# A change to a kernel

A Trainium2 kernel in Tile. Each change is traced through the code before it is run; then its result is given, and at the end why.

## The inputs

From the reference program:

~~~python
kernel_name = 'mk_adaln_d1_jaxref_r4_555c22'
~~~

The reference program's inputs, by name, type and shape:

~~~text
L0_attn_x: float32 [4, 512, 512]
L0_attn_Wq: float32 [512, 2048]
L0_attn_bq: float32 [2048]
L0_attn_Wk: float32 [512, 2048]
L0_attn_bk: float32 [2048]
L0_attn_Wv: float32 [512, 2048]
L0_attn_bv: float32 [2048]
L0_attn_Wo: float32 [2048, 512]
L0_attn_bo: float32 [512]
L0_ffn_gate_weight: float32 [8, 512]
L0_ffn_w_gate: float32 [8, 352, 512]
L0_ffn_w_up: float32 [8, 352, 512]
L0_ffn_w_down: float32 [8, 512, 352]
L0_ffn_sw_gate: float32 [704, 512]
L0_ffn_sw_up: float32 [704, 512]
L0_ffn_sw_down: float32 [512, 704]
L0_c: float32 [4, 512]
L0_wmod: float32 [512, 3072]
~~~

## The kernel

This version passes the check below. Parts that the changes do not touch are left out, as marked.

~~~python
from contextlib import ExitStack
import concourse.bass as bass
import concourse.tile as tile
from concourse import mybir
from concourse._compat import with_exitstack
from concourse.masks import make_causal_mask, make_identity
F32 = mybir.dt.float32
AF = mybir.ActivationFunctionType
ALU = mybir.AluOpType
AX = mybir.AxisListType
PSUM = bass.MemoryType.PSUM
P = 128
B, S, D = 4, 512, 512
H, DH = 16, 128
NE, F, NSH = 8, 352, 2
NC = D // P
NTB = S // P
GH = 4
NG = H // GH
HW = S // 2
QT = S // H
FCH = [(0, 128), (128, 128), (256, 96)]
FS = NSH * F
SCH = [(i * P, min(P, FS - i * P)) for i in range(-(-FS // P))]
EW = 2 * NC * F + len(FCH) * D
SW = 2 * NC * FS + len(SCH) * D
EGU = 2 * NC * F
TOPK = 2
CAP = B * S
NT = TOPK * B * S // P + NE - 1
NFILL = 15
NROW = NE * CAP + (NE - 1) * P
I32 = mybir.dt.int32
MASKED = -3.0e38
EPS = 1e-5
SA, CA, GA, SB, CB, GB = range(6)
# ... lines 37 to 55 left out
):
    nc = tc.nc
    qscale = DH**-0.5
    ENG = mybir.EngineType
    const = ctx.enter_context(tc.tile_pool(name="const", bufs=1))
    psum = ctx.enter_context(tc.tile_pool(name="psum", bufs=2, space=PSUM))
    small = ctx.enter_context(tc.tile_pool(name="small", bufs=4))
    work = ctx.enter_context(tc.tile_pool(name="work", bufs=2))
    banks = ExitStack()
    attention = True
    psum2 = banks.enter_context(tc.tile_pool(name="psum2", bufs=1, space=PSUM))
    def bank(tag, name):
        if tag in ("ps", "pt"):
            return psum.tile([P, 512], F32, tag=tag, name=name)
        bufs = {"w": 3, "po": 1}.get(tag) if attention else 2
        return psum2.tile([P, 512], F32, tag=tag, bufs=bufs, name=name)
    ident = const.tile([P, P], F32, name="ident")
    make_identity(nc, ident)
    cmask = const.tile([P, P], F32, name="cmask")
    make_causal_mask(nc, cmask, mask_val=MASKED)
    ones = const.tile([P, P], F32, name="ones")
    nc.gpsimd.memset(ones, 1.0)
    before = const.tile([P, P], F32, name="before")
    nc.gpsimd.affine_select(
        out=before,
        in_=ones,
        compare_op=ALU.is_gt,
        fill=0.0,
        base=0,
        pattern=[[1, P]],
        channel_multiplier=-1,
    )
    rank = const.tile([P, NE], F32, name="rank")
    slot0 = const.tile([P, NE], F32, name="slot0")
    full = const.tile([P, B * NTB], F32, name="full")
    ltri = const.tile([P, NE, NE], F32, name="ltri")
    tileno = const.tile([P, NT], F32, name="tileno")
# ... lines 93 to 101 left out
    nothing = const.tile([P, P], F32, name="nothing")
    nc.gpsimd.memset(nothing, 0.0)
    dram = ctx.enter_context(tc.tile_pool(name="dram", bufs=1, space=bass.MemoryType.DRAM))
    xs = dram.tile([NROW, D], F32, name="xs")
    ys = dram.tile([NT * P, D], F32, name="ys")
    cT = const.tile([P, NC, B], F32, name="cT")
    nc.sync.dma_start(out=cT, in_=cond)
    bqT = const.tile([P, H], F32, name="bqT")
    bkT = const.tile([P, H], F32, name="bkT")
    bvT = const.tile([P, H], F32, name="bvT")
    gwT = const.tile([P, NC, NE], F32, name="gwT")
    mod = const.tile([P, 2, NC, B], F32, name="mod")
    hots = [const.tile([P, B * NTB, NE], F32, name=f"hots_{k}") for k in range(TOPK)]
    cw = [const.tile([P, B * NTB], F32, name=f"cw_{k}") for k in range(TOPK)]
    slots = [const.tile([P, B * NTB], I32, name=f"slots_{k}") for k in range(TOPK)]
    at = const.tile([P, B * NTB, NE], F32, name="at")
    seen = const.tile([P, B * NTB + 1, NE], F32, name="seen")
    nc.gpsimd.memset(seen[:, 0, :], 0.0)
    xr = dram.tile([B - 1, P, NTB * D], F32, name="xr")
    h2 = dram.tile([B, P, NC * S], F32, name="h2")
    xres = {}
    mod_rows = dram.tile([6, B, D], F32, name="mod_rows")
    cs = small.tile([P, NC, B], F32, tag="cs", bufs=1, name="cs")
    nc.scalar.activation(cs, cT, AF.Silu)
    def load_wmod(pool, tag, sec):
        wm = pool.tile([P, NC, D], F32, tag=tag, bufs=2 if tag == "kT" else 1, name=f"wm_{sec}")
        nc.sync.dma_start(
            out=wm,
            in_=wmod[:, sec * D : (sec + 1) * D].rearrange("(c p) n -> p c n", p=P),
        )
        return wm
    def modulate(sec, wm):
        pm = bank("ps", f"pm_{sec}")[:B, :]
        for c in range(NC):
            nc.tensor.matmul(
                pm, lhsT=cs[:, c, :], rhs=wm[:, c, :], start=(c == 0), stop=(c == NC - 1)
            )
        row = work.tile([B, D], F32, tag="gy", name=f"row_{sec}")
        if sec in (CA, CB):
            nc.vector.tensor_scalar_add(row, pm, 1.0)
        elif sec in (SA, SB):
            nc.vector.tensor_copy(row, pm)
        else:
            sgn = work.tile([B, D], F32, tag="gy", name=f"sgn_{sec}")
            nc.vector.tensor_scalar(sgn, pm, 0.0, 2.0, op0=ALU.is_ge, op1=ALU.mult)
            nc.vector.tensor_scalar_mul(row, pm, -1.0)
            nc.vector.tensor_max(row, row, pm)
            nc.vector.tensor_scalar_max(row, row, 0.25)
            nc.vector.tensor_scalar_add(sgn, sgn, -1.0)
            nc.vector.tensor_mul(row, row, sgn)
        if sec in (SA, CA):
            pt = bank("pt", f"pmt_{sec}")
            for c in range(NC):
                nc.tensor.transpose(
                    pt[:, c * B : (c + 1) * B], row[:, c * P : (c + 1) * P], ident[:B, :B]
                )
            nc.vector.tensor_copy(
                mod[:, sec].rearrange("p c b -> p (c b)"), pt[:, : NC * B]
            )
        else:
            nc.sync.dma_start(out=mod_rows[sec], in_=row)
    def spread(dst, sec, b=None):
        if b is None:
            src = mod_rows[sec].unsqueeze(0).to_broadcast([P, B, D])
        else:
            src = mod_rows[sec, b : b + 1, :].to_broadcast([P, D])
        nc.sync.dma_start(out=dst, in_=src)
    right = ExitStack()
    left = ExitStack()
    h2s = {}
    def normed(b, n):
        if n == 1:
            src = xh = late["first"]
        else:
            src = xres[b]
            xh = work.tile([P, NTB, D], F32, tag="xh", bufs=1, name=f"xh_{n}_{b}")
            rows = [
                work.tile([P, D], F32, tag=f"rows{k}", bufs=1, name=f"rows{k}_{b}")
                for k in range(2)
            ]
            spread(rows[0], CB, b)
            spread(rows[1], SB, b)
        mv = small.tile([P, NTB, 2], F32, tag="mv", name=f"mv_{n}_{b}")
        for t in range(NTB):
            st = small.tile([P, 6], F32, tag="st", name=f"st_{n}_{b}_{t}")
            nc.vector.bn_stats(st, src[:, t, :])
            nc.vector.bn_aggr(mv[:, t, :], st)
            if t == 1:
                yield
        rstd = small.tile([P, NTB], F32, tag="rstd", name=f"rstd_{n}_{b}")
        nc.vector.tensor_scalar_add(rstd, mv[:, :, 1], EPS)
        nc.vector.reciprocal(rstd, rstd)
        nc.scalar.activation(rstd, rstd, AF.Sqrt)
        yield
        for t in range(NTB):
            nc.vector.tensor_scalar(
                xh[:, t, :],
                src[:, t, :],
                mv[:, t, 0:1],
                rstd[:, t : t + 1],
                op0=ALU.subtract,
                op1=ALU.mult,
            )
            if n == 2:
                nc.vector.tensor_mul(xh[:, t, :], xh[:, t, :], rows[0])
                nc.gpsimd.tensor_add(xh[:, t, :], xh[:, t, :], rows[1])
            if t == 1:
                yield
        late[b] = xh
    def turned_block(b, n, xh, c):
        pt = bank("pt", f"pln_{n}_{b}_{c}")
        for t in range(NTB):
            nc.tensor.transpose(
                pt[:, t * P : (t + 1) * P], xh[:, t, c * P : (c + 1) * P], ident
            )
        return pt
    def turn(b, c, xh, dst):
        pt = turned_block(b, 1, xh, c)
        kh, c2 = divmod(c, 2)
        dst = dst[:, 2 * kh : 2 * kh + 2, c2, :]
        pt = pt.rearrange("p (s w) -> p s w", s=2)
        scale, shift = mod[:, CA, c, b : b + 1], mod[:, SA, c, b : b + 1]
        if c2 == 0:
            nc.scalar.activation(dst, pt, AF.Identity, bias=shift, scale=scale)
        else:
            nc.vector.tensor_scalar(
                dst, pt, scale, shift, op0=ALU.mult, op1=ALU.add
            )
    def bc(a):
        return a.unsqueeze(2).to_broadcast([P, NTB, NE])
    def route(b, xh):
        def t8(tag):
            return small.tile([P, NTB, NE], F32, tag=tag, bufs=2, name=f"{tag}_{b}")
        def t1(tag):
            return small.tile([P, NTB], F32, tag=tag, bufs=2, name=f"{tag}_{b}")
        sc, red = t8("sc"), t1("red")
        hTs = {}
        def logits(c):
            pl = bank("w" if attention else "po", f"prt_{b}_{c}")[:, : NTB * NE]
            for t in range(NTB):
                nc.tensor.matmul(
# ... lines 243 to 249 left out
            if c == 0:
                nc.vector.tensor_copy(sc, pl)
            else:
                nc.vector.tensor_add(sc, sc, pl)
        for c in range(NC):
            pt = turned_block(b, 2, xh, c)
            if b + 1 < B:
                hTs[c] = work.tile([P, S], F32, tag="gy", name=f"hT_{b}_{c}")
            else:
                hTs[c] = h2s[b][:, c, :]
            nc.scalar.copy(hTs[c], pt)
            if b + 1 < B:
                nc.sync.dma_start(out=h2[b, :, c * S : (c + 1) * S], in_=hTs[c])
            if c > 0:
                logits(c - 1)
            yield
        logits(NC - 1)
        nc.vector.tensor_reduce(red, sc, AX.X, ALU.max)
        nc.vector.tensor_tensor(sc, sc, bc(red), ALU.subtract)
        nc.scalar.activation(sc, sc, AF.Exp)
        nc.vector.tensor_reduce(red, sc, AX.X, ALU.add)
        nc.vector.reciprocal(red, red)
        nc.vector.tensor_tensor(sc, sc, bc(red), ALU.mult)
        blks = slice(b * NTB, (b + 1) * NTB)
        def top(k):
            best, first = t1(f"m{k}"), t1(f"f{k}")
            hot = hots[k][:, blks, :]
            nc.vector.tensor_reduce(best, sc, AX.X, ALU.max)
            nc.vector.tensor_tensor(hot, sc, bc(best), ALU.is_equal)
            nc.vector.tensor_tensor(
                hot, hot, rank.unsqueeze(1).to_broadcast([P, NTB, NE]), ALU.mult
            )
            nc.vector.tensor_reduce(first, hot, AX.X, ALU.max)
            nc.vector.tensor_tensor(hot, hot, bc(first), ALU.is_equal)
            return best, hot
        m1, hot1 = top(0)
        nc.vector.scalar_tensor_tensor(
            sc, hot1, -2.0, sc, op0=ALU.mult, op1=ALU.add
        )
        m2, hot2 = top(1)
        den = t1("den")
        nc.vector.tensor_add(den, m1, m2)
        nc.vector.tensor_scalar_add(den, den, 1e-20)
# ... lines 293 to 295 left out
        yield
        hit = t8("hit")
        nc.vector.tensor_add(hit, hot1, hot2)
        for t in range(NTB):
            k = b * NTB + t
            nc.vector.tensor_add(seen[:, k + 1, :], seen[:, k, :], hit[:, t, :])
        pr = bank("pt", f"prk_{b}")[:, : NTB * NE]
        nc.tensor.matmul(
            pr, lhsT=before, rhs=hit.rearrange("p t e -> p (t e)"), start=True, stop=False
        )
        nc.tensor.matmul(
            pr,
            lhsT=ones,
# ... lines 309 to 312 left out
        nc.vector.tensor_tensor(
            at[:, blks, :],
            pr.rearrange("p (t e) -> p t e", e=NE),
            slot0.unsqueeze(1).to_broadcast([P, NTB, NE]),
            ALU.add,
        )
        for k, hot in ((0, hot1), (1, hot2)):
            mine, slot = t8("mine"), t1("slot")
            nc.vector.tensor_mul(mine, hot, at[:, blks, :])
            nc.vector.tensor_reduce(slot, mine, AX.X, ALU.add)
            nc.vector.tensor_copy(slots[k][:, blks], slot)
            for t in range(NTB):
                sent = nc.gpsimd.indirect_dma_start(
# ... lines 326 to 328 left out
                    ),
                    in_=xh[:, t, :],
                    in_offset=None,
                )
# ... lines 333 to 335 left out
    def plan_tiles(shp):
        def t(tag, *dims, dt=F32):
            return shp.tile([P, *dims], dt, tag=tag, name=tag)
        def over(a, n):
            return a.unsqueeze(1).to_broadcast([P, n, a.shape[1]])
        def each(a, n):
            return a.unsqueeze(2).to_broadcast([P, a.shape[1], n])
        pn = bank("pt", "pn")[:, :NE]
        nc.tensor.matmul(pn, lhsT=ones, rhs=seen[:, B * NTB, :], start=True, stop=True)
        count = t("count", NE)
        nc.vector.tensor_copy(count, pn)
        begun = t("begun", NE, B * NTB)
        nc.vector.tensor_tensor(
            begun, each(count, B * NTB), over(full, NE), ALU.is_gt
        )
        tiles = t("tiles", NE)
        nc.vector.tensor_reduce(tiles, begun, AX.X, ALU.add)
        upto = t("upto", NE, NE)
        nc.vector.tensor_tensor(upto, ltri, over(tiles, NE), ALU.mult)
        ends = t("ends", NE)
        nc.vector.tensor_reduce(ends, upto, AX.X, ALU.add)
        past = t("past", NT, NE)
        nc.vector.tensor_tensor(past, each(tileno, NE), over(ends, NT), ALU.is_ge)
        which = t("which", NT)
        nc.vector.tensor_reduce(which, past, AX.X, ALU.add)
        nc.vector.tensor_scalar_min(which, which, float(NE - 1))
        expert_of = t("expert_of", NT, dt=I32)
        nc.vector.tensor_copy(expert_of, which)
        step = t("step", NE)
        nc.vector.tensor_scalar(
            step, tiles, float(-P), float(CAP), op0=ALU.mult, op1=ALU.add
        )
        nc.vector.tensor_tensor(past, past, over(step, NT), ALU.mult)
        nc.vector.tensor_reduce(which, past, AX.X, ALU.add)
        nc.vector.scalar_tensor_tensor(
            which, tileno, float(P), which, op0=ALU.mult, op1=ALU.add
        )
        row_of = t("row_of", NT, dt=I32)
        nc.vector.tensor_copy(row_of, which)
        move = t("move", NE)
        nc.vector.tensor_sub(move, ends, tiles)
        nc.vector.scalar_tensor_tensor(
            move, move, float(P), slot0, op0=ALU.mult, op1=ALU.subtract
        )
        nc.vector.tensor_add(at, at, over(move, B * NTB))
        rows = []
        for k in range(TOPK):
            mine, row, found = t("mine", B * NTB, NE), t("row", B * NTB), t(f"rows{k}", B * NTB, dt=I32)
            nc.vector.tensor_mul(mine, hots[k], at)
            nc.vector.tensor_reduce(row, mine, AX.X, ALU.add)
            nc.vector.tensor_copy(found, row)
            rows.append(found)
        return expert_of, row_of, rows
    PROD = [(0, 0), (1, 2), (6, 3), (3, 6), (4, 1), (5, 5), (2, 4)]
    def sums_of_a(eng, w):
        eng.tensor_add(w[:, 4], w[:, 2], w[:, 3])
        eng.tensor_sub(w[:, 2], w[:, 0], w[:, 2])
        eng.tensor_sub(w[:, 5], w[:, 4], w[:, 0])
        eng.tensor_sub(w[:, 6], w[:, 1], w[:, 5])
    def sums_of_b(eng, w):
        eng.tensor_sub(w[:, 4], w[:, 3], w[:, 1])
        eng.tensor_sub(w[:, 1], w[:, 1], w[:, 0])
        eng.tensor_sub(w[:, 5], w[:, 3], w[:, 1])
        eng.tensor_sub(w[:, 6], w[:, 5], w[:, 2])
    att = left.enter_context(tc.tile_pool(name="att", bufs=2))
    wts = right.enter_context(tc.tile_pool(name="wts", bufs=2, side="right"))
    def seven(name, n, mm, take):
        def product(k):
            w = bank("w", f"w{k}_{name}")[:, :n]
            mm(k - 1, w)
            return w
        def tmp(k):
            return att.tile(
                [P, n], F32, tag=f"{k}_{n}", bufs=1, name=f"{k}_{name}"
            )
        p1, u2, u3 = (tmp(k) for k in ("p1", "u2", "u3"))
        p5 = tmp("p5") if "p5" in take else None
        take["p1"](p1, product(1))
        yield
        take["11"](product(2), p1)
        yield
        take["u2"](u2, product(6), p1)
        yield
        take["u3"](u3, product(7), u2)
        yield
        w5 = product(5)
        if "p5" in take:
            take["p5"](p5, w5)
        take["22"](p5 if "p5" in take else w5, u3)
        u4 = None
        if "u4" in take:
            u4 = tmp("u4")
            take["u4"](u4, p5 if "p5" in take else w5, u2)
        yield
        take["21"](product(4), u3)
        yield
        take["12"](product(3), *((p5, u2) if u4 is None else (u4,)))
    sbk = const.tile([P, H], F32, name="sbk")
    dbk = const.tile([P, H // 2], F32, name="dbk")
    dbq = const.tile([P, H // 2], F32, name="dbq")
    def load_wq(j):
        w = wts.tile([P, 7, 2, DH], F32, tag="wq", name="wq")
        nc.sync.dma_start(out=w[:, :4].rearrange("p q c n -> p (q c n)"), in_=wq[j])
        sums_of_a(nc.gpsimd, w)
        return w
    def load_wk(i):
        w = wts.tile([P, 7, 2, DH], F32, tag="wk", name="wk")
        nc.sync.dma_start(out=w[:, :4].rearrange("p q c n -> p (q c n)"), in_=wk[i])
        sums_of_a(nc.gpsimd, w)
        return w
    def load_wv(g):
        w = wts.tile([P, 7, 2, 2 * DH], F32, tag="wv", bufs=1, name="wv")
        nc.sync.dma_start(out=w[:, :4].rearrange("p q c n -> p (q c n)"), in_=wv[g])
        sums_of_a(nc.gpsimd, w)
        return w
    def load_wo(b, g):
        w = att.tile([P, 2, 7, HW], F32, tag="wo", bufs=1, name=f"wo_{b}_{g}")
        nc.sync.dma_start(
            out=w[:, :, :4, :].rearrange("p h q n -> p h (q n)"),
            in_=wo[g].rearrange("p (h q) -> p h q", h=2),
        )
        nc.gpsimd.tensor_mul(
            w[:, :, :4, :].rearrange("p h (k s) n -> p h k (s n)", k=2),
            w[:, :, :4, :].rearrange("p h (k s) n -> p h k (s n)", k=2),
            ga_bc[b].unsqueeze(1).unsqueeze(1).to_broadcast([P, 2, 2, D]),
        )
        sums_of_b(nc.gpsimd, w.rearrange("p h q n -> p q h n"))
        return w
    def project_q(b, j, w, qT):
        def mm(i, dst):
            sa, sb_ = PROD[i]
            for c in range(2):
                nc.tensor.matmul(
                    dst,
                    lhsT=w[:, sa, c, :],
                    rhs=h7[b][:, sb_, c, :],
                    start=c == 0,
                    stop=c == 1,
                )
        tokens = qT.rearrange("p (t j) -> p t j", j=H)
        def out(r, s):
            return tokens[:, s * HW : (s + 1) * HW, j + r * (H // 2)]
        bias, d = bqT[:, j : j + 1], dbq[:, j : j + 1]
        yield from seven(
            f"q_{b}_{j}",
            HW,
            mm,
            {
                "p1": lambda o, p: nc.scalar.activation(o, p, AF.Identity, bias=bias),
                "u2": lambda o, p, u: nc.vector.tensor_add(o, p, u),
                "u3": lambda o, p, u: nc.vector.scalar_tensor_tensor(
                    o, p, d, u, op0=ALU.add, op1=ALU.add
                ),
                "22": lambda p, u3: nc.vector.tensor_add(out(1, 1), p, u3),
                "u4": lambda o, p, u2: nc.vector.tensor_add(o, p, u2),
                "21": lambda p, u3: nc.vector.tensor_sub(out(1, 0), u3, p),
                "11": lambda p, p1: nc.vector.tensor_add(out(0, 0), p, p1),
                "12": lambda p, u4: nc.vector.tensor_add(out(0, 1), p, u4),
            },
        )
    def project_k(b, g, ws2, kT):
        def mm(k, dst):
            sa, sb_ = PROD[k]
            for q in range(2):
                for c in range(2):
                    nc.tensor.matmul(
                        dst[:, q * HW : (q + 1) * HW],
                        lhsT=ws2[q][:, sa, c, :],
                        rhs=h7[b][:, sb_, c, :],
                        start=q == 0 and c == 0,
                        stop=q == 1 and c == 1,
                    )
        def out(r, s):
            return kT[:, :, r, s * HW : (s + 1) * HW]
        def by_pair(a):
            return a.rearrange("p (q n) -> p q n", q=2)
        def biased(o, p, biases, scale):
            for q in range(2):
                nc.scalar.activation(
                    o[:, q], p[:, q], AF.Identity, bias=biases[q], scale=scale
                )
        def add(o, p, u, scale=qscale):
            nc.vector.scalar_tensor_tensor(
                o, by_pair(p), scale, by_pair(u), op0=ALU.mult, op1=ALU.add
            )
# ... lines 521 to 523 left out
        def u3(o, p, u):
            biased(by_pair(o), by_pair(p), d, qscale)
            nc.gpsimd.tensor_add(o, o, u)
# ... lines 527 to 539 left out
                "u4": lambda o, p5, u2: nc.gpsimd.tensor_add(o, p5, u2),
# ... lines 541 to 544 left out
    def halves(a):
        return a.rearrange("p (t n) -> p t n", t=2)
    def project_v(b, g, w, v):
        def mm(k, dst):
            sa, sb_ = PROD[k]
            for t2 in range(2):
                for c in range(2):
                    nc.tensor.matmul(
                        dst[:, t2 * HW : (t2 + 1) * HW],
                        lhsT=h7[b][:, sb_, c, t2 * P : (t2 + 1) * P],
                        rhs=w[:, sa, c, :],
                        start=t2 == 0 and c == 0,
                        stop=t2 == 1 and c == 1,
                    )
        def out(r, s):
            return v[:, 2 * s : 2 * s + 2, r * HW : (r + 1) * HW]
# ... lines 561 to 573 left out
                "u4": lambda o, p5, u2: nc.gpsimd.tensor_add(o, p5, u2),
# ... lines 575 to 578 left out
    def project_out(b, g, oSs, w):
        def mm(k, dst):
            sa, sb_ = PROD[k]
            for t2 in range(2):
                for hp in range(2):
                    nc.tensor.matmul(
                        dst[:, t2 * HW : (t2 + 1) * HW],
                        lhsT=oSs[hp][:, sa, t2 * P : (t2 + 1) * P],
                        rhs=w[:, hp, sb_, :],
                        start=t2 == 0 and hp == 0,
                        stop=t2 == 1 and hp == 1,
                    )
        def into(r, s):
            return xres[b][:, 2 * r : 2 * r + 2, s * HW : (s + 1) * HW]
        def add(eng, r, s, *terms):
            for t in terms:
                eng.tensor_add(into(r, s), into(r, s), halves(t))
        def last(p, p5, u2):
            add(nc.vector, 0, 1, p)
            add(nc.gpsimd, 0, 1, p5, u2)
        def less(p, u3):
            nc.vector.tensor_sub(into(1, 0), into(1, 0), halves(p))
            add(nc.gpsimd, 1, 0, u3)
        def first(p, p1):
            add(nc.vector, 0, 0, p)
            add(nc.gpsimd, 0, 0, p1)
        yield from seven(
# ... lines 606 to 608 left out
            {
                "p1": lambda o, p: nc.scalar.copy(o, p),
                "u2": lambda o, p, u: nc.vector.tensor_add(o, p, u),
                "u3": lambda o, p, u: nc.vector.tensor_add(o, p, u),
# ... lines 613 to 619 left out
    QO = [i * (i + 1) // 2 * P for i in range(NTB)]
    KO = [0, 512, 896, 1152]
    def scores(name, u, h, qT, kT, prob):
        rsum = small.tile([P, NTB], F32, tag="rsum", name=f"rsum_{name}")
        for i in range(NTB):
# ... lines 625 to 635 left out
            nmax = small.tile([P, 1], F32, tag="nmax", name=f"nmax_{name}_{i}")
# ... lines 637 to 641 left out
            if i + 1 == NTB:
                nc.vector.reciprocal(rsum, rsum)
                for k in range(NTB):
                    blk = prob[:, QO[k] : QO[k] + (k + 1) * P]
                    nc.scalar.mul(blk, blk, rsum[:, k : k + 1])
            else:
                yield
    def attend(name, u, h, prob, v, oS):
        probT = att.tile([P, 10 * P], F32, tag="probT", bufs=1, name=f"probT_{name}")
        for js in ((0,), (1,), (2, 3)):
            pt = bank("pt", f"ppt_{name}_{js[0]}")
            at = 0
            for j in js:
                for i in range(j, NTB):
                    nc.tensor.transpose(
                        pt[:, at : at + P],
                        prob[:, QO[i] + j * P : QO[i] + (j + 1) * P],
                        ident,
                    )
                    at += P
            dst = probT[:, KO[js[0]] : KO[js[0]] + at]
            if js[0] != 1:
                nc.vector.tensor_copy(dst, pt[:, :at])
            else:
                nc.scalar.copy(dst, pt[:, :at])
            yield
        po = bank("po", f"po_{name}")
        for j in range(NTB):
            nc.tensor.matmul(
                po[:, j * P :],
                lhsT=v()[:, j, u * DH : (u + 1) * DH],
                rhs=probT[:, KO[j] : KO[j] + (NTB - j) * P],
                start=(j == 0),
                stop=(j == NTB - 1),
            )
        nc.scalar.activation(
            oS[:, u % 2 : 4 : 2, :],
            po.rearrange("p (s n) -> p s n", s=2),
            AF.Identity,
            bias=bvT[:, h : h + 1],
        )
        if u % 2 == 1:
            sums_of_a(nc.gpsimd, oS)
    h7, ga_bc, late = {}, {}, {}
    def load_first(b):
        late["first"] = work.tile([P, NTB, D], F32, tag="xh", bufs=1, name=f"xh_1_{b}")
        nc.sync.dma_start(
            out=late["first"], in_=x[b].rearrange("(t p) d -> p t d", p=P)
        )
    def load_x(b):
        xres[b] = work.tile([P, NTB, D], F32, tag="xres", bufs=1, name=f"xres_{b}")
        nc.sync.dma_start(out=xres[b], in_=x[b].rearrange("(t p) d -> p t d", p=P))
    load_first(0)
    wm = load_wmod(att, "v", SA)
    wm2 = load_wmod(att, "kT", CA)
    for dst, src in ((bqT, bq), (bkT, bk), (bvT, bv), (gwT, router)):
        nc.sync.dma_start(out=dst, in_=src)
    wk_t = [load_wk(0), load_wk(1)]
    wq_t = [load_wq(0), load_wq(1)]
    wv_t = [load_wv(0)]
    nc.vector.tensor_scalar_mul(sbk, bkT, qscale)
    nc.vector.tensor_sub(dbk, sbk[:, 1:H:2], sbk[:, 0:H:2])
    nc.vector.tensor_sub(dbq, bqT[:, H // 2 :], bqT[:, : H // 2])
    bo_bc = const.tile([P, D], F32, name="bo_bc")
    def quadrants(b):
        h7[b] = att.tile([P, 7, 2, HW], F32, tag="h7", bufs=1, name=f"h7_{b}")
        for c in range(NC):
            turn(b, c, late["first"], h7[b])
            if c == NC - 1:
                sums_of_b(nc.vector, h7[b])
            else:
                yield
    def with_bias(b):
        ga_bc[b] = att.tile([P, D], F32, tag="ga_bc", bufs=1, name=f"ga_bc_{b}")
        spread(ga_bc[b], GA, b)
        gbo = work.tile([P, D], F32, tag="gy", name=f"gbo_{b}")
        nc.gpsimd.tensor_mul(gbo, bo_bc, ga_bc[b])
        for t in range(NTB):
            nc.gpsimd.tensor_add(xres[b][:, t, :], xres[b][:, t, :], gbo)
    NGB = B * NG
    kTs, vs, oSs, wos, qTs = {}, {}, {}, {}, {}
    def next_k(G):
        b, g = divmod(G, NG)
        kTs[G] = att.tile([P, 2, 2, S], F32, tag="kT", name=f"kT_{b}_{g}")
        yield from project_k(b, g, [wk_t.pop(0), wk_t.pop(0)], kTs[G])
        if G + 1 < NGB:
            wk_t.extend(load_wk(2 * ((g + 1) % NG) + q) for q in range(2))
    def next_q(b, j):
        if j == 0:
            qTs[b] = att.tile([P, H * S], F32, tag="qT", bufs=1, name=f"qT_{b}")
        yield from project_q(b, j, wq_t.pop(0), qTs[b])
        if j + 2 < H // 2 or b + 1 < B:
            wq_t.append(load_wq((j + 2) % (H // 2)))
    def queries(b):
        return in_order(*(next_q(b, j) for j in range(H // 2)))
    def next_v(G):
        b, g = divmod(G, NG)
        vs[G] = att.tile([P, NTB, GH * DH], F32, tag="v", bufs=1, name=f"v_{G}")
        yield from project_v(b, g, wv_t.pop(0), vs[G])
        if G + 1 < NGB:
            wv_t.append(load_wv((g + 1) % NG))
    def next_o(G):
        yield from project_out(*divmod(G, NG), oSs.pop(G), wos.pop(G))
        if (G + 1) % NG:
            wos[G + 1] = load_wo(*divmod(G + 1, NG))
    def first_half(G, u, prob):
        b, g = divmod(G, NG)
        yield from scores(f"{G}_{u}", u, g * GH + u, qTs[b], kTs[G], prob)
    def second_half(G, u, prob):
        if u % 2 == 0:
            oSs.setdefault(G, []).append(
                att.tile([P, 7, HW], F32, tag="oS", name=f"oS_{G}_{u}")
            )
        h = G % NG * GH + u
        yield from attend(f"{G}_{u}", u, h, prob, lambda: vs[G], oSs[G][-1])
    def second_norm(b):
        yield from normed(b, 2)
        nc.sync.dma_start(out=xr[b], in_=xres[b].rearrange("p t d -> p (t d)"))
        yield
        yield from route(b, late[b])
    def by_turns(*gens):
        gens = list(gens)
        while gens:
            for gen in list(gens):
                if next(gen, gens) is gens:
                    gens.remove(gen)
                yield
    def in_order(*gens):
        for gen in gens:
            while next(gen, gens) is not gens:
                yield
            yield
    def steps(gen, n):
        for k in range(n):
            next(gen)
            if k + 1 < n:
                yield
    def weave(main, n, fill, count):
        done = 0
        for k in range(n):
            next(main, None)
            while done * n < count * (k + 1):
                done += 1
                next(fill, None)
    def drain(gen):
        for _ in gen:
            pass
    SEVEN = 7
    with tc.manual_schedule(engines={ENG.PE, ENG.SP}):
        modulate(SA, wm)
        modulate(CA, wm2)
        drain(normed(0, 1))
        drain(quadrants(0))
        drain(next_k(0))
        weave(queries(0), 8 * SEVEN, next_v(0), SEVEN)
        mods = [GA, SB, CB, GB]
        wm = load_wmod(work, "xh", mods[0])
        pending = None
        fill = iter(())
        for G in range(NGB):
            b, g = divmod(G, NG)
            for u in range(GH):
                prob = att.tile([P, 10 * P], F32, tag="prob", name=f"prob_{G}_{u}")
                parts = [first_half(G, u, prob)]
                if pending is not None:
                    parts.append(second_half(*pending))
                pending = (G, u, prob)
                count = 0
                if u == 0:
                    fill = next_k(G + 1) if g == 0 else iter(())
                    count = 2
                elif u == 1 and g > 0:
                    fill = in_order(next_v(G), next_o(G - 1))
                    count = 2 * SEVEN
                elif u == 2 and g == 3 and b + 1 < B:
                    fill = in_order(quadrants(b + 1), next_k(G + 1))
                    count = NC
                elif u == 2 and 0 < g < 3:
                    fill = next_k(G + 1)
                    count = 3
                    if g == 2 and b + 1 < B:
                        fill = by_turns(fill, normed(b + 1, 1))
                        count = 5
                else:
                    count = 4 if g < 3 else SEVEN
                if g == 0 and b > 0:
                    if u == 0:
                        late["second"] = second_norm(b - 1)
                        fill = by_turns(fill, steps(late["second"], 9))
                    count = (4, 4, 5, 3)[u]
                main = by_turns(*parts)
                next(parts[0])
                weave(main, 4 * len(parts), fill, count)
                if u == 3 or (u == 1 and g > 0):
                    drain(fill)
                    fill = iter(())
                if b > 0 and (g, u) == (1, 0):
                    drain(late["second"])
                if g == 3 and u == 3 and b + 1 < B:
                    long = in_order(second_half(*pending), next_o(G), next_v(G + 1))
                    weave(queries(b + 1), 8 * SEVEN, long, 4 + 2 * SEVEN)
                    pending = None
                if mods:
                    modulate(mods[0], wm)
                    if mods.pop(0) == GA:
                        load_x(0)
                        nc.sync.dma_start(out=bo_bc, in_=bo.to_broadcast([P, D]))
                        with_bias(0)
                        wos[0] = load_wo(0, 0)
                    if mods:
                        wm = load_wmod(work, "xh", mods[0])
                if b + 1 < B:
                    if (g, u) == (1, 2):
                        load_first(b + 1)
                if b > 0 and (g, u) == (0, 3):
                    load_x(b)
                    with_bias(b)
                    wos[G] = load_wo(b, 0)
                k, n = GH * G + u - 1, NROW // P // NFILL
                if 0 <= k < NFILL:
                    nc.sync.dma_start(
                        out=xs[k * n * P : (k + 1) * n * P, :].rearrange(
                            "(p n) (c w) -> p (n c) w", p=P, w=P
                        ),
                        in_=nothing.unsqueeze(1).to_broadcast([P, n * NC, P]),
                    )
            if G == NGB - 1:
                right.close()
        shp = right.enter_context(tc.tile_pool(name="shared", bufs=1, side="right"))
        ws = shp.tile([P, 2 * NC * FS], F32, name="ws")
        nc.sync.dma_start(out=ws, in_=wshr[:, : 2 * NC * FS])
        drain(second_half(*pending))
        drain(next_o(NGB - 1))
    left.close()
    banks.close()
    moe = left.enter_context(tc.tile_pool(name="moe", bufs=2, reuse_waits="tile"))
    attention = False
    psum2 = banks.enter_context(tc.tile_pool(name="psum3", bufs=2, space=PSUM))
    gb_bc = moe.tile([P, B, D], F32, tag="gb_bc", bufs=1, name="gb_bc")
    sgu = ws.rearrange("p (w c f) -> p w c f", w=2, c=NC)
    sdn = moe.tile([P, len(SCH), D], F32, tag="sdn", bufs=1, name="sdn")
    def shared_hidden(b, k):
# ... lines 884 to 895 left out
        sg = moe.tile([P, S], F32, tag="sg", name=f"sg_{b}_{k}")
        nc.scalar.activation(sg[:fn, :], pg[:fn, :], AF.Silu)
        hid = moe.tile([P, S], F32, tag="hid", bufs=len(SCH) + 1, name=f"hid_{b}_{k}")
        nc.vector.tensor_mul(hid[:fn, :], sg[:fn, :], pu[:fn, :])
        return hid
    def shared_down(b, hids):
        for t in range(NTB):
# ... lines 903 to 912 left out
            sy = work.tile([P, D], F32, tag="gy", name=f"sy_{bt}")
# ... lines 914 to 917 left out
    wgu = [moe.tile([P, EGU], F32, tag=f"wgu{j}", bufs=1, name=f"wgu{j}") for j in range(2)]
    wdn = [moe.tile([P, EW - EGU], F32, tag=f"wdn{j}", bufs=1, name=f"wdn{j}") for j in range(2)]
    expert = {}
    def other(i):
        if i < 2:
            return {}
        return dict(
            cond=expert[i] != expert[i - 2]
        )
    def load_in(i):
        expert[i] = e = nc.sync.value_load(
            expert_of[0:1, i : i + 1], min_val=0, max_val=NE - 1
        )
        nc.sync.dma_start(
            out=wgu[i % 2],
            in_=wexp[bass.ds(e, 1), :, :EGU].rearrange("o p w -> p (o w)"),
            **other(i),
        )
    def load_rows(i):
        r = nc.sync.value_load(row_of[0:1, i : i + 1], min_val=0, max_val=NROW - P)
        xt = moe.tile([P, D], F32, tag="xt", bufs=3, name=f"xt_{i}")
        nc.sync.dma_start(out=xt, in_=xs[bass.ds(r, P), :])
        return xt
    def load_down(i):
        e = expert[i]
        nc.sync.dma_start(
            out=wdn[i % 2],
            in_=wexp[bass.ds(e, 1), :, EGU:].rearrange("o p w -> p (o w)"),
            **other(i),
        )
    def tile_in(i, xt):
        pt = bank("pt", f"pxt_{i}")
        for c in range(NC):
            nc.tensor.transpose(
                pt[:, c * P : (c + 1) * P], xt[:, c * P : (c + 1) * P], ident
            )
        xT = moe.tile([P, NC, P], F32, tag="xT", name=f"xT_{i}")
        nc.vector.tensor_copy(xT.rearrange("p c s -> p (c s)"), pt)
        return xT
    def tile_hidden(i, xT):
# ... lines 958 to 969 left out
        sg = moe.tile([P, F], F32, tag="tsg", name=f"tsg_{i}")
        nc.scalar.activation(sg, pg[:, :F], AF.Silu)
        ht = moe.tile([P, F], F32, tag="ht", name=f"ht_{i}")
        nc.vector.tensor_mul(ht, sg, pu[:, :F])
        return ht
    def tile_turn(i, ht):
        pt = bank("pt", f"pht_{i}")
        for k, (f0, fn) in enumerate(FCH):
            nc.tensor.transpose(pt[:fn, k * P : (k + 1) * P], ht[:, f0 : f0 + fn], ident)
        hT_t = moe.tile([P, len(FCH), P], F32, tag="hTt", name=f"hTt_{i}")
        nc.vector.tensor_copy(
            hT_t[:, 0:2, :].rearrange("p k s -> p (k s)"), pt[:, : 2 * P]
        )
        nc.scalar.copy(hT_t[:96, 2, :], pt[:96, 2 * P : 3 * P])
        return hT_t
    def tile_down(i, hT_t):
        py = bank("po", f"pyt_{i}")
        for k, (_, fn) in enumerate(FCH):
# ... lines 988 to 994 left out
        yt = moe.tile([P, D], F32, tag="yt", name=f"yt_{i}")
        nc.scalar.copy(yt, py)
        return yt
    def keep(i, yt):
        nc.sync.dma_start(out=ys[i * P : (i + 1) * P, :], in_=yt)
    half = B // 2
    def finish(bt):
        b, t = divmod(bt, NTB)
        nc.sync.dma_start(out=out[b, t * P : (t + 1) * P, :], in_=xres[b][:, t, :])
    y_sb = []
    def fetch(n, bt):
        if not y_sb:
            y_sb.append(work.tile([P, 2, TOPK, D], F32, tag="xh", bufs=1, name="y_sb"))
        y = y_sb[0][:, n % 2]
        for k in range(TOPK):
            nc.gpsimd.indirect_dma_start(
                out=y[:, k, :],
                out_offset=None,
                in_=ys,
                in_offset=bass.IndirectOffsetOnAxis(ap=rows[k][:, bt : bt + 1], axis=0),
            )
    def combine(n, bt):
        b, t = divmod(bt, NTB)
        y1, y2 = (y_sb[0][:, n % 2, k, :] for k in range(TOPK))
        nc.vector.tensor_scalar_mul(y1, y1, cw[0][:, bt : bt + 1])
        nc.vector.scalar_tensor_tensor(
            y2, y2, cw[1][:, bt : bt + 1], y1, op0=ALU.mult, op1=ALU.add
        )
        nc.vector.tensor_mul(y2, y2, gb_bc[:, b, :])
        nc.gpsimd.tensor_add(xres[b][:, t, :], xres[b][:, t, :], y2)
        if b < half:
            finish(bt)
    with tc.manual_schedule(engines={ENG.PE, ENG.DVE, ENG.Activation, ENG.SP}):
        def load_h2(b):
            h2s[b] = moe.tile([P, NC, S], F32, tag="h2", bufs=2, name=f"h2s_{b}")
            nc.sync.dma_start(out=h2s[b].rearrange("p c s -> p (c s)"), in_=h2[b])
        load_h2(0)
        nc.sync.dma_start(
            out=sdn.rearrange("p k d -> p (k d)"), in_=wshr[:, 2 * NC * FS :]
        )
        spread(gb_bc, GB)
        load_h2(1)
        for b in range(B - 1):
            xres[b] = moe.tile([P, NTB, D], F32, tag=f"xr{b}", bufs=1, name=f"xr_{b}")
            nc.sync.dma_start(out=xres[b].rearrange("p t d -> p (t d)"), in_=xr[b])
        steps = [(b, k) for b in range(B) for k in range(len(SCH))]
        first, rest = steps[: len(steps) // 2], steps[len(steps) // 2 :]
        hids = {b: [] for b in range(B)}
        def shared(b, k):
            hids[b].append(shared_hidden(b, k))
            if k == 0 and b % half > 0:
                shared_down(b - 1, hids.pop(b - 1))
        for n, step in enumerate(first):
            shared(*step)
            if n == 0:
                for _ in normed(B - 1, 2):
                    pass
                xh = late[B - 1]
            elif n == 2:
                h2s[B - 1] = moe.tile([P, NC, S], F32, tag="h2b", bufs=1, name="h2s_last")
                routing = route(B - 1, xh)
                next(routing)
            elif 2 < n < 7:
                next(routing)
            elif n == 7:
                next(routing)
                expert_of, row_of, rows = plan_tiles(shp)
                load_h2(2)
            elif n == 8:
                load_in(0)
                load_in(1)
                load_down(0)
                load_down(1)
            elif n == 10:
                xts = {0: load_rows(0), 1: load_rows(1)}
        shared_down(half - 1, hids.pop(half - 1))
        turned = {0: tile_in(0, xts.pop(0))}
        flat, made = {}, {}
        for i in range(NT + 1):
            if i < NT:
                ht = tile_hidden(i, turned.pop(i))
                if i + 2 < NT:
                    load_in(i + 2)
                    xts[i + 2] = load_rows(i + 2)
                if i + 1 < NT:
                    turned[i + 1] = tile_in(i + 1, xts.pop(i + 1))
            if i >= 1:
                yt = tile_down(i - 1, flat.pop(i - 1))
                if i + 1 < NT:
                    load_down(i + 1)
# ... lines 1085 to 1088 left out
        for n, step in enumerate(rest):
            if n == 0:
                fetch(0, order[0])
                fetch(1, order[1])
            elif n <= len(order) // 2:
                for m in (2 * n - 2, 2 * n - 1):
                    combine(m, order[m])
                    if m + 2 < len(order):
                        fetch(m + 2, order[m + 2])
            shared(*step)
        shared_down(B - 1, hids.pop(B - 1))
    banks.close()
    left.close()
    right.close()
def kernel(**inputs):
# ... lines 1104 to 1107 left out
    def per_head(v):
        return v.reshape(H, DH).T
    def by_chunk(w):
        e, k, n = w.shape
        c = -(-k // P)
        full = np.zeros((e, c * P, n), w.dtype)
        full[:, :k] = w
        return full.reshape(e, c, P, n).transpose(0, 2, 1, 3).reshape(e, P, c * n)
    def chunked(w):
        return w.T.reshape(NC, P, w.shape[0]).transpose(1, 0, 2)
    def by_quadrant(w, r):
        n = w.shape[-1]
        w = w.reshape(2, 2, P, 2, r, n)
        return w.transpose(4, 2, 3, 0, 1, 5).reshape(r, P, 8 * n)
# ... lines 1122 to 1124 left out
    given = {
# ... lines 1126 to 1132 left out
        ),
        "wo": wo_h.reshape(NG, 2, 2, DH, 2, HW)
        .transpose(0, 3, 1, 2, 4, 5)
        .reshape(NG, P, 8 * HW),
        "bq": per_head(a["attn_bq"]),
        "bk": per_head(a["attn_bk"]),
        "bv": per_head(a["attn_bv"]),
        "bo": a["attn_bo"].reshape(1, D),
        "cond": chunked(a["c"]),
        "wmod": a["wmod"],
# ... lines 1143 to 1162 left out
    for name, v in given.items():
        v = np.ascontiguousarray(v)
        arrays[f"in_{name}_dram"] = v
        args.append(
            nc.dram_tensor(
# ... lines 1168 to 1170 left out
    args.append(nc.dram_tensor("out_0_dram", (B, S, D), F32, kind="ExternalOutput").ap())
# ... lines 1172 to 1176 left out
~~~

## The check

Each version is built for the chip and then run in the instruction-level simulator with its race detector on. The run must end, and the outputs must be finite and agree with the reference within bounds. A version can fail by a data race, a semaphore race, a deadlock, NaN or inf, wrong values, a read of memory that it has not written, or a refusal by the build. The simulator fills memory that was never written with NaN and refuses most reads of bytes that still belong to an earlier tile. Tile gives a tile its slot at its first write; tiles of one tag take their slots in the order in which the code first writes them, while other ready work may be reordered; a deadlock over slots is found when the kernel is built. The race detector takes semaphore waits and drains, with what follows from them, as order. Queue order serves between TensorE's matmuls and transposes, except in the row-tile case below; on another engine it does not order a compute instruction's write after an earlier compute instruction's read, whatever the distance. It also counts as data races, when nothing orders them, two engines on one PSUM bank and 32-partition quadrant, reads included; two matmuls from different row tiles of one tiling mode into one bank and quadrant; and two Pool instructions in which different Q7 cores both read or both write the same 16 partitions, the cores being counted from each operand's start partition. A wait on an engine's compute instruction covers its earlier compute instructions. Most reads of SBUF or PSUM bytes last written under another tensor's name are refused, padding included.

## Change 1, to the kernel above

~~~diff
--- before.py
+++ after.py
@@ -175,12 +175,7 @@
         else:
             src = xres[b]
             xh = work.tile([P, NTB, D], F32, tag="xh", bufs=1, name=f"xh_{n}_{b}")
-            rows = [
-                work.tile([P, D], F32, tag=f"rows{k}", bufs=1, name=f"rows{k}_{b}")
-                for k in range(2)
-            ]
-            spread(rows[0], CB, b)
-            spread(rows[1], SB, b)
+            rows = late["mod"]
         mv = small.tile([P, NTB, 2], F32, tag="mv", name=f"mv_{n}_{b}")
         for t in range(NTB):
             st = small.tile([P, 6], F32, tag="st", name=f"st_{n}_{b}_{t}")
@@ -208,6 +203,13 @@
             if t == 1:
                 yield
         late[b] = xh
+    def load_rows_of(b):
+        late["mod"] = [
+            work.tile([P, D], F32, tag=f"rows{k}", bufs=1, name=f"rows{k}_{b}")
+            for k in range(2)
+        ]
+        spread(late["mod"][0], CB, b)
+        spread(late["mod"][1], SB, b)
     def turned_block(b, n, xh, c):
         pt = bank("pt", f"pln_{n}_{b}_{c}")
         for t in range(NTB):
@@ -270,6 +272,7 @@
         nc.vector.tensor_reduce(red, sc, AX.X, ALU.add)
         nc.vector.reciprocal(red, red)
         nc.vector.tensor_tensor(sc, sc, bc(red), ALU.mult)
+        yield
         blks = slice(b * NTB, (b + 1) * NTB)
         def top(k):
             best, first = t1(f"m{k}"), t1(f"f{k}")
@@ -283,6 +286,7 @@
             nc.vector.tensor_tensor(hot, hot, bc(first), ALU.is_equal)
             return best, hot
         m1, hot1 = top(0)
+        yield
         nc.vector.scalar_tensor_tensor(
             sc, hot1, -2.0, sc, op0=ALU.mult, op1=ALU.add
         )
@@ -299,6 +303,7 @@
         for t in range(NTB):
             k = b * NTB + t
             nc.vector.tensor_add(seen[:, k + 1, :], seen[:, k, :], hit[:, t, :])
+        yield
         pr = bank("pt", f"prk_{b}")[:, : NTB * NE]
         nc.tensor.matmul(
             pr, lhsT=before, rhs=hit.rearrange("p t e -> p (t e)"), start=True, stop=False
@@ -316,6 +321,7 @@
             slot0.unsqueeze(1).to_broadcast([P, NTB, NE]),
             ALU.add,
         )
+        yield
         for k, hot in ((0, hot1), (1, hot2)):
             mine, slot = t8("mine"), t1("slot")
             nc.vector.tensor_mul(mine, hot, at[:, blks, :])
@@ -424,7 +430,7 @@
         take["22"](p5 if "p5" in take else w5, u3)
         u4 = None
         if "u4" in take:
-            u4 = tmp("u4")
+            u4 = tmp("p1")
             take["u4"](u4, p5 if "p5" in take else w5, u2)
         yield
         take["21"](product(4), u3)
@@ -702,7 +708,6 @@
     nc.vector.tensor_scalar_mul(sbk, bkT, qscale)
     nc.vector.tensor_sub(dbk, sbk[:, 1:H:2], sbk[:, 0:H:2])
     nc.vector.tensor_sub(dbq, bqT[:, H // 2 :], bqT[:, : H // 2])
-    bo_bc = const.tile([P, D], F32, name="bo_bc")
     def quadrants(b):
         h7[b] = att.tile([P, 7, 2, HW], F32, tag="h7", bufs=1, name=f"h7_{b}")
         for c in range(NC):
@@ -711,11 +716,13 @@
                 sums_of_b(nc.vector, h7[b])
             else:
                 yield
-    def with_bias(b):
+    def load_ga(b):
         ga_bc[b] = att.tile([P, D], F32, tag="ga_bc", bufs=1, name=f"ga_bc_{b}")
         spread(ga_bc[b], GA, b)
+    def with_bias(b):
         gbo = work.tile([P, D], F32, tag="gy", name=f"gbo_{b}")
-        nc.gpsimd.tensor_mul(gbo, bo_bc, ga_bc[b])
+        nc.sync.dma_start(out=gbo, in_=bo.to_broadcast([P, D]))
+        nc.gpsimd.tensor_mul(gbo, gbo, ga_bc[b])
         for t in range(NTB):
             nc.gpsimd.tensor_add(xres[b][:, t, :], xres[b][:, t, :], gbo)
     NGB = B * NG
@@ -750,7 +757,7 @@
     def second_half(G, u, prob):
         if u % 2 == 0:
             oSs.setdefault(G, []).append(
-                att.tile([P, 7, HW], F32, tag="oS", name=f"oS_{G}_{u}")
+                att.tile([P, 7, HW], F32, tag="oS", bufs=3, name=f"oS_{G}_{u}")
             )
         h = G % NG * GH + u
         yield from attend(f"{G}_{u}", u, h, prob, lambda: vs[G], oSs[G][-1])
@@ -787,15 +794,29 @@
         for _ in gen:
             pass
     SEVEN = 7
+    def rest_of_modulation():
+        mods = [GA, SB, CB, GB]
+        wm = load_wmod(work, "xh", mods[0])
+        while mods:
+            yield
+            modulate(mods[0], wm)
+            if mods.pop(0) == GA:
+                load_x(0)
+                load_ga(0)
+                with_bias(0)
+                wos[0] = load_wo(0, 0)
+            if mods:
+                wm = load_wmod(work, "xh", mods[0])
+            yield
     with tc.manual_schedule(engines={ENG.PE, ENG.SP}):
         modulate(SA, wm)
         modulate(CA, wm2)
         drain(normed(0, 1))
         drain(quadrants(0))
         drain(next_k(0))
-        weave(queries(0), 8 * SEVEN, next_v(0), SEVEN)
-        mods = [GA, SB, CB, GB]
-        wm = load_wmod(work, "xh", mods[0])
+        fill = by_turns(next_v(0), rest_of_modulation())
+        weave(queries(0), 8 * SEVEN, fill, 2 * SEVEN + 1)
+        drain(fill)
         pending = None
         fill = iter(())
         for G in range(NGB):
@@ -806,57 +827,55 @@
                 if pending is not None:
                     parts.append(second_half(*pending))
                 pending = (G, u, prob)
-                count = 0
                 if u == 0:
-                    fill = next_k(G + 1) if g == 0 else iter(())
-                    count = 2
-                elif u == 1 and g > 0:
-                    fill = in_order(next_v(G), next_o(G - 1))
-                    count = 2 * SEVEN
-                elif u == 2 and g == 3 and b + 1 < B:
-                    fill = in_order(quadrants(b + 1), next_k(G + 1))
-                    count = NC
-                elif u == 2 and 0 < g < 3:
-                    fill = next_k(G + 1)
-                    count = 3
-                    if g == 2 and b + 1 < B:
-                        fill = by_turns(fill, normed(b + 1, 1))
-                        count = 5
+                    if g == 0 and b > 0:
+                        fill, count = next_o(G - 1), SEVEN
+                    elif g == 0:
+                        fill, count = next_k(G + 1), 2
+                    elif g == 1 and b > 0:
+                        fill, count = by_turns(next_k(G + 1), late["second"]), 2 * SEVEN
+                    elif g < 3:
+                        fill, count = next_k(G + 1), SEVEN
+                    else:
+                        fill, count = iter(()), 0
+                elif g == 0:
+                    if u == 1 and b > 0:
+                        late["second"] = second_norm(b - 1)
+                        fill = by_turns(next_k(G + 1), steps(late["second"], SEVEN))
+                    count = 5 if b > 0 else (0, 2, 2, 1)[u]
+                elif u == 1:
+                    fill, count = next_v(G), 9
+                elif u == 2:
+                    fill, count = next_o(G - 1), 5
+                    if g == 3 and b + 1 < B:
+                        fill, count = by_turns(fill, quadrants(b + 1)), SEVEN + NC
+                    elif g == 2 and b + 1 < B:
+                        fill, count = by_turns(fill, normed(b + 1, 1)), SEVEN
+                elif g == 3 and b + 1 < B:
+                    fill, count = next_k(G + 1), SEVEN
                 else:
-                    count = 4 if g < 3 else SEVEN
-                if g == 0 and b > 0:
-                    if u == 0:
-                        late["second"] = second_norm(b - 1)
-                        fill = by_turns(fill, steps(late["second"], 9))
-                    count = (4, 4, 5, 3)[u]
+                    count = 4
                 main = by_turns(*parts)
                 next(parts[0])
                 weave(main, 4 * len(parts), fill, count)
-                if u == 3 or (u == 1 and g > 0):
+                if u == 3 or g * u > 0 and u < 2 or u == 0 and G > 0 or g == 3:
                     drain(fill)
                     fill = iter(())
-                if b > 0 and (g, u) == (1, 0):
-                    drain(late["second"])
                 if g == 3 and u == 3 and b + 1 < B:
-                    long = in_order(second_half(*pending), next_o(G), next_v(G + 1))
-                    weave(queries(b + 1), 8 * SEVEN, long, 4 + 2 * SEVEN)
+                    long = in_order(second_half(*pending), next_v(G + 1))
+                    weave(queries(b + 1), 8 * SEVEN, long, 4 + SEVEN)
                     pending = None
-                if mods:
-                    modulate(mods[0], wm)
-                    if mods.pop(0) == GA:
-                        load_x(0)
-                        nc.sync.dma_start(out=bo_bc, in_=bo.to_broadcast([P, D]))
-                        with_bias(0)
-                        wos[0] = load_wo(0, 0)
-                    if mods:
-                        wm = load_wmod(work, "xh", mods[0])
                 if b + 1 < B:
-                    if (g, u) == (1, 2):
+                    if (g, u) == (2, 0):
                         load_first(b + 1)
+                if b > 0 and (g, u) == (0, 1):
+                    load_ga(b)
+                    wos[G] = load_wo(b, 0)
                 if b > 0 and (g, u) == (0, 3):
                     load_x(b)
                     with_bias(b)
-                    wos[G] = load_wo(b, 0)
+                if (g, u) == (3, 0):
+                    load_rows_of(b)
                 k, n = GH * G + u - 1, NROW // P // NFILL
                 if 0 <= k < NFILL:
                     nc.sync.dma_start(
~~~

### Trace

1. The diff, in order.
   - `normed`: `rows` (work tags `rows0`, `rows1`, bufs=1) now comes from `late["mod"]`.
   - New `load_rows_of(b)`: two tiles, two `spread` DMAs from `mod_rows`.
   - `route`: four new `yield` lines, after the softmax, after `top(0)`, after the `seen` loop, and after the write of `at`.
   - `seven`: `u4` uses tag `p1_{n}`.
   - `bo_bc` is removed; `with_bias` loads `bo` into `gbo` (tag `gy`); `load_ga` is split off.
   - `oS`: bufs 2 to 3.
   - `rest_of_modulation` is woven into the first queries.
   - Main loop: new fills, counts and drains; `load_first` at (2,0), `load_ga`/`load_wo` at (0,1), `load_x`/`with_bias` at (0,3), `load_rows_of` at (3,0).

2. Rows. For batch b they are written after (3,0) and read by `normed(b, 2)` at (0,2) of b+1, or in the last phase for b=3. Both `CB` and `SB` rows are in `mod_rows` by then, because `drain(fill)` finishes `rest_of_modulation` before the loop. The previous rows' readers were emitted by (0,3). `load_rows_of` has no `b + 1 < B` guard, so batch 3 gets its rows too. Written before read.

3. `u4` in the slot of `p1`. Is `p1` read after `u4` is written? `take["11"]` and `take["u2"]` take `p1` earlier; `take["12"]` receives `u4` or `(p5, u2)`. No later reader. The repeated name also occurs for `name="wq"` tiles, and queries (n=256) and v (n=512) use separate tags.

4. `gbo` through SP. At (0,3), `steps(late["second"], SEVEN)` has run three steps of `normed`, the `xr` DMA, and c=0, 1, 2 of `route`. Tag `gy` has two slots: hT0, hT1, hT2, then `gbo`. `gbo` needs hT1's slot, whose readers are `logits(1)` (step 7) and the h2 DMA, both earlier on PE and SP. hT3 then waits at worst for `logits(2)`; PE reaches those matmuls without needing the hT3 copy. `tensor_mul(gbo, gbo, ga_bc[b])` is SBUF only, legal for GpSimd. No cycle.

5. `oS` with three slots. At g=2 with b+1<B, fill `by_turns(next_o, normed)` makes 7 calls at u=2: o1 n1 o2 n2 o3 n3 o4. At u=3, count 4 gives n4, o5, o6, o7 at k=0, 2, 4, 6. The second half's fourth step, which writes `oS_G_2`, is also at k=6 and precedes o7 in code. Does the ACT write wait for o7's PE reads while PE waits for ACT? The `po` matmuls come before, o7's matmuls need a "w" bank and the old oS, and neither depends on the new oS. PE passes on, so no deadlock. At g=1 `next_o` ends at k=2, before the write.

6. `v` at u=1. `next_v(G)` with count 9 over n=8 gives 2, 3, 4, 5, 6, 7 calls by k=5; `attend`'s po matmuls run at k=6. All seven calls precede the read of `vs[G]`. The previous `vs[G-1]` had its last read at u=0.

7. Other moved lines.
   - `wos`: `next_o(G-1)` at (0,0) is drained before `load_wo(b, 0)` at (0,1), and `ga_bc[b]` is written just before.
   - `xres[b]` is loaded after the `xr` DMA of step 4.
   - `h7[b+1]` is written at (3,2), after `next_v` of g=3 was drained at (3,1).
   - `xh`: `late["second"]` is drained at (1,0), `load_first` follows at (2,0).

8. Space, per partition, from printed tiles.
   - const: 6080 without `bo_bc`.
   - small: 1920 for the tiles seen.
   - work: gy 4096, xh 8192, rows 4096, xres 8192, giving 24576.
   - att: temporaries 3072 + 8192, wo 14336, probT 5120, h7 14336, ga_bc 2048, kT 16384, v 8192, qT 32768, prob 10240, oS 21504, giving 136192.
   - wts: 14336 × 3 = 43008.
   - Sum: 211776. The Trainium skill's SBUF page gives 224 less 16 KiB, about 208 KiB, so about 1,100 bytes remain. Any tiles in left-out lines (`scores`, `route`) are not counted; nothing printed exceeds the limit.

9. The new yields in `route`: do all its drivers make enough calls? For b=0, 1, 2 the remainder is finished by `drain(fill)` at (1,0). For b=3 the driver is the last phase, which the diff does not touch: `routing = route(B - 1, xh)` and `next(routing)` at n=2, `elif 2 < n < 7` at n=3, 4, 5, 6, and one at n=7. That is six calls.
   - Calls 1 to 4: c=0, 1, 2, 3, each ending at the loop's `yield`.
   - Call 5: `logits(3)` and the softmax, stopping at the first new `yield`.
   - Call 6: `top(0)`, stopping at the second new `yield`.

   Without the new yields, call 5 ended at the yield before `hit` and call 6 ran the rest. (For call 6 not to raise StopIteration a closing yield must sit in the left-out tail; the new stopping point lies in printed code before it.)

10. What is then missing for batch 3: `top(1)`, the left-out lines after `den`, `hit`, the four additions into `seen[:, 13..16, :]`, `at[:, 12:16]`, `slots`, and the indirect DMAs into `xs`. No later printed statement advances `routing`. A left-out line could not help `plan_tiles(shp)`, which follows the sixth call directly in printed code.

11. First consumer: `nc.tensor.matmul(pn, lhsT=ones, rhs=seen[:, B * NTB, :], ...)`, index 16. The printed writers of `seen` are the memset of index 0 and the k+1 additions; batches 0 to 2 reach index 12. Index 16 is never written. The simulator fills it with NaN, so `count` is NaN. Later `mul(mine, hots[k], at)` also reads unwritten blocks 12 to 15 of `at` and of `hots[1]`.

12. Does the NaN vanish? If `is_gt` on NaN gives 0, `tiles` and `ends` become 0, `past` all 1, and `row_of` becomes 16384 + 128·t, up to 21248 against `max_val=NROW - P` = 17152. That would be an out-of-bounds row, still downstream of the unwritten read.

13. Weighing: slots, order and printed space close. The certain fault, on every schedule, is `route(B - 1)` halting after `top(0)` while `plan_tiles` reads `seen[:, 16, :]`. It is met first as a read of never-written memory; NaN (E) is the nearest alternative label. The forecast is a failure of kind G.

Verdict before the run: it reads memory that it has not written, or goes out of bounds (chance of passing: 3 in 100).

### Result

The version read memory that it had not written, or went out of bounds.

~~~text
RuntimeError: Attempt to read data for sbuf tensor seen_189 (id: 29) accessed memory that's uninitialized
~~~

## Trying a fix

Steps 9 to 11 found it: `seen_189` is `seen`, whose index 16 `plan_tiles` reads while `route(B - 1)` has stopped after `top(0)`. The repair must finish `routing` before `plan_tiles(shp)`; draining it at `n == 7` keeps every new yield for the other batches.

~~~diff
--- before.py
+++ after.py
@@ -1077,5 +1077,5 @@
                 next(routing)
             elif n == 7:
-                next(routing)
+                drain(routing)
                 expert_of, row_of, rows = plan_tiles(shp)
                 load_h2(2)
~~~

`drain(routing)` emits `top(1)`, `hit`, the `seen` additions, `at`, `slots` and the scatters ahead of `plan_tiles`, whatever the number of yields. It also serves if the generator ends there. Only the first `top` call and what follows move behind the shared step of `n == 7`; no tile is added. The remaining risk is a fault that the early stop hid, such as a race around the moved loads; the printed orders make that unlikely. Chance of passing: 87 in 100.

The patched version passed the check.

The run confirms that draining `routing` before `plan_tiles(shp)` cures the fault; it was not run on a chip. It gives up the late yields as pauses for the last batch; extra calls under `2 < n < 7` would keep some. The forecast's "what follows move" is too wide: `hit` and the later lines stood behind the shared step of `n == 7` before the change as well.

## Why change 1 failed

The deciding rule is in the code: a generator emits only as far as it is advanced. Before the change the fifth call ran through `top(1)` and the sixth through the rest, which protected the planning reads.

A chip would be harmed too: the last batch's `slots`, `at` and rows of `xs` are never produced, and the plan would use leftover bytes (not run).

The trace in hindsight. The forecast before the run was right, and step 9 decided it by setting the driver's calls against the yields of `route`. One clause of step 11 is false: `mul(mine, hots[k], at)` does not read unwritten blocks of `at`, because `tensor_add(at, at, over(move, B * NTB))` reads them first and writes all of `at`. For `hots[1]` the clause holds. The recounts agree: 211776 bytes, about 1,100 left, 21248 against 17152.

Step 9's closing yield "in the left-out tail" is an inference from unseen lines, not needed for the finding, and the drain does not depend on it. The kernel reached the simulator, so space held. Step 12's `is_gt` on NaN is a guess and was not run: the run ended at the refused read of `seen`, so the NaN `count` of step 11 did not arise either. In the patched version the drain emits the writers of `hots[1]` and `at` for the last batch before `plan_tiles` reads them.

To carry over. When yields are added to a generator that emits instructions, recount the calls of every driver, and check that one which counts `next` still reaches the last write before the first reader.
